# A change to a kernel

A Trainium2 kernel in raw Bass. Each change is traced through the code before it is run; then its result is given, and at the end why.

## The inputs

From the reference program:

~~~python
kernel_name = 'mk_seq_preln_d1_jaxref_r4_8678d0'
_drawn_inputs = setup_inputs
def setup_inputs(seed: int=0):
    np.random.seed(seed)
    _w = jnp.asarray
    def _L0_attn_setup():
        import math
        import jax, jax.numpy as jnp
        import numpy as np
        N_HEADS = 8
        EPS = 1e-05
        key = jax.random.key(seed)
        ks = jax.random.split(key, 5)
        B, L, D = (4, 512, 256)
        w_scale = 0.02
        return {'x': jax.random.normal(ks[0], (B, L, D), dtype=jnp.float32), 'Wq': jax.random.normal(ks[1], (D, D), dtype=jnp.float32) * w_scale, 'Wk': jax.random.normal(ks[2], (D, D), dtype=jnp.float32) * w_scale, 'Wv': jax.random.normal(ks[3], (D, D), dtype=jnp.float32) * w_scale, 'Wo': jax.random.normal(ks[4], (D, D), dtype=jnp.float32) * w_scale, 'gn_weight': jnp.ones((D,), dtype=jnp.float32), 'gn_bias': jnp.zeros((D,), dtype=jnp.float32)}
    _L0_attn_in = _L0_attn_setup()
    def _L0_ffn_setup():
        import jax, jax.numpy as jnp
        import numpy as np
        MAX_VAL = 100.0
        key = jax.random.key(seed)
        k1, k2, k3 = jax.random.split(key, 3)
        B, S, D_IN, D_OUT = (4, 2048, 256, 256)
        x = jax.random.normal(k1, (B, S, D_IN), dtype=jnp.float32)
        weights = jax.random.normal(k2, (D_OUT, D_IN), dtype=jnp.float32)
        scale = jnp.ones((D_OUT,), dtype=jnp.float32)
        bias = jax.random.normal(k3, (D_OUT,), dtype=jnp.float32)
        return {'x': x, 'weights': weights, 'scale': scale, 'bias': bias}
    _L0_ffn_in = _L0_ffn_setup()
    _d = {'L0_attn_x': _L0_attn_in['x'], 'L0_attn_Wq': _L0_attn_in['Wq'], 'L0_attn_Wk': _L0_attn_in['Wk'], 'L0_attn_Wv': _L0_attn_in['Wv'], 'L0_attn_Wo': _L0_attn_in['Wo'], 'L0_attn_gn_weight': _L0_attn_in['gn_weight'], 'L0_attn_gn_bias': _L0_attn_in['gn_bias'], 'L0_ffn_weights': _L0_ffn_in['weights'], 'L0_ffn_scale': _L0_ffn_in['scale'], 'L0_ffn_bias': _L0_ffn_in['bias']}
    _x0 = _d['L0_attn_x']
    _d['L0_attn_x'] = jax.random.normal(jax.random.fold_in(jax.random.key(seed), 1), (8, 512, 256), dtype=_x0.dtype)
    del _x0
    return _d
def setup_inputs(seed=0):
    import zlib
    import numpy as np
    out = dict(_drawn_inputs(seed))
    spreads = {'L0_attn_gn_weight': (1.0, 0.2),
     'L0_attn_gn_bias': (0.0, 0.298),
     'L0_ffn_scale': (1.0, 0.2)}
    factors = {}
    for name, (base, spread) in spreads.items():
        noise = np.random.default_rng([zlib.crc32(name.encode()), seed]).standard_normal(out[name].shape)
        drawn = base * np.exp(spread * noise) if base else spread * noise
        out[name] = jnp.asarray(drawn.astype(out[name].dtype))
    for name, factor in factors.items():
        out[name] = (out[name] * factor).astype(out[name].dtype)
    return out
~~~

## The kernel

This version passes the check below. Parts that the changes do not touch are left out, as marked.

~~~python
from contextlib import ExitStack
import numpy as np
import concourse.bass as bass
from concourse import mybir
F32 = mybir.dt.float32
F16 = mybir.dt.float16
ALU = mybir.AluOpType
ACT = mybir.ActivationFunctionType
P = 128
B = 8
L = 512
D = 256
H = 8
DH = D // H
KC = D // P
HG = P // DH
NT = L // P
EPS = 1e-5
MAX_VAL = 100.0
class Seq:
    def __init__(self, offset, turn=None):
        self.offset, self.turn = offset, turn
        self.parity = offset % 2
    def __add__(self, k):
        return Seq(self.offset + k, self.turn)
    def count(self, each, more=0):
        fixed = self.offset * each + more
        return fixed if self.turn is None else self.turn * (2 * each) + fixed
    def same_parity_count(self, each, more=0):
        fixed = self.offset // 2 * each + more
# ... lines 31 to 37 stand in the diff
    with ExitStack() as ctx:
        def sb(name, shape, dt=F32):
# ... lines 40 to 49 stand in the diff
        cols = sb("cols", [P, 4, KC])
        dq = sb("dq", [P, KC, L])
        dk = sb("dk", [P, KC, L])
        sq = sb("sq", [P, 4, P])
        ident, causal, same_head, head_avg = (sq[:, n, :] for n in range(4))
        neg_half = sb("neg_half", [P, NT])
        dve_gate, pool_gate = sb("dve_gate", [P, 1]), sb("pool_gate", [P, 1])
        xs = [sb(f"xs{p}", [P, NT, D]) for p in range(2)]
        st1 = sb("st1", [P, NT, 6])
        mv1 = sb("mv1", [P, NT, 2])
        nm1 = sb("nm1", [P, NT])
# ... lines 61 to 67 stand in the diff
        v = sb("v", [P, NT, D])
        probs = [sb(f"probs{p}", [P, HG, P]) for p in range(2)]
# ... lines 70 to 76 stand in the diff
        gve = sb("gve", [P, KC])
        grs = sb("grs", [P, KC])
        gscale = sb("gscale", [P, KC])
# ... lines 80 to 91 stand in the diff
        fT = sb("fT", [P, KC, L])
        clipped = sb("clipped", [P, NT, D])
# ... lines 94 to 103 stand in the diff
        state_ps = sem("state_ps")
        y_ps = sem("y_ps")
        xn2T_ps, ffn_ps, back_ps = sem("xn2T_ps"), sem("ffn_ps"), sem("back_ps")
        aggr1, ln1_st = sem("aggr1"), sem("ln1_st")
        q_sb, k_sb = sem("q_sb"), sem("k_sb")
        gn_st = sem("gn_st")
        x1_sb = sem("x1_sb")
# ... lines 111 to 126 stand in the diff
                odd = Seq(1, r)
                step(odd, True)
                step(odd + 1, True)
            step(Seq(B - 1), True, last=True)
            step(Seq(B), False, last=True)
        block = ctx.enter_context(nc.Block())
        @block.sync
        def _(sp):
            def load_x(s):
                if not s.is_(1):
                    sp.wait_ge(xn_ok, (s + -1).count(1))
# ... lines 138 to 151 stand in the diff
                    return
                prev = cur + -1
                if not last:
                    load_x(cur + 1)
                sp.wait_ge(res_ok, prev.count(1, 1 + FREE))
                sp.dma_start(out_v[prev.count(1)], res[prev.parity][:, :, :]).then_inc(stored[prev.parity], 16)
            steps(sp, step)
            for p in range(2):
                sp.wait_ge(stored[p], 16 * (B // 2) + FREE)
        @block.tensor
        def _(pe):
            def xn_transposes(s, kc):
                if kc == 0:
                    pe.wait_ge(xn_ok, s.count(1, 1))
# ... lines 166 to 192 stand in the diff
                    c = 2 * half + j
                    for g in range(KC):
                        mm = pe.transpose(ps[:, 2 + half, j * D + g * P:j * D + (g + 1) * P],
                                          kT[:, g, c * P:(c + 1) * P], ident)
                mm.then_inc(ktok_ps, 1)
            def scores(s, u):
                c, g = divmod(u, KC)
                for h in range(HG):
                    rows = slice(h * DH, (h + 1) * DH)
                    mm = pe.matmul(ps[:, h, 0:P], kT[rows, g, c * P:(c + 1) * P], qT[rows, g, c * P:(c + 1) * P],
                                   start=True, stop=True)
                mm.then_inc(scores_ps, 1)
            def update_state(s, c):
                if c == 0:
                    pe.wait_ge(v_sb, s.count(2, 2))
                else:
                    pe.wait_ge(state_sb, s.count(3, c))
                for g in range(KC):
                    mm = pe.matmul(ps[:, STATE, g * P:(g + 1) * P], ktok[:, c, g * P:(g + 1) * P],
                                   v[:, c, g * P:(g + 1) * P], start=(c == 0 and g == 0), stop=(c == NT - 2),
                                   skip_group_check=True)
                mm.then_inc(state_ps, 1)
            def outputs(s, u):
                c, g = divmod(u, KC)
                ys = ps[:, Y + g, c * P:(c + 1) * P]
# ... lines 218 to 221 left out
                              start=True, stop=False, skip_group_check=True)
                for h in range(HG):
# ... lines 224 to 234 stand in the diff
            def ffn(s, o):
                n = 0
                for part in (hi, lo):
                    for kc in range(KC):
                        mm = pe.matmul(ps[:, MISC, :], wsign[:, kc, o * P:(o + 1) * P], part[:, kc, :],
                                       start=(n == 0), stop=(n == 2 * KC - 1))
                        n += 1
                mm.then_inc(ffn_ps, 1)
            def back_transposes(s, half):
                for j in range(2):
                    t = 2 * half + j
                    for o in range(KC):
                        mm = pe.transpose(ps[:, MISC, j * D + o * P:j * D + (o + 1) * P],
                                          fT[:, o, t * P:(t + 1) * P], ident)
                mm.then_inc(back_ps, 1)
            def misc(n, cur, has_cur, last):
                prev = cur + -1
                has_prev = not (cur.is_(0))
                if n is None:
                    return
                if n < 2 and not last:
                    nxt = cur + 1
# ... lines 257 to 269 stand in the diff
                if n == 3:
                    pe.wait_ge(lo_sb, prev.count(2, 1))
                    xn2_transposes(prev, 1)
                if n == 4:
                    pe.wait_ge(lo_sb, prev.count(2, 2))
                    ffn(prev, 0)
                if n == 5:
                    pe.wait_ge(fT_sb, prev.count(2, 1))
                    ffn(prev, 1)
                if n == 6:
                    pe.wait_ge(fT_sb, prev.count(2, 2))
                    back_transposes(prev, 0)
# ... lines 282 to 312 stand in the diff
                    project_v(cur, 1)
                    pe.wait_ge(k_sb, cur.count(2, 2))
# ... lines 315 to 355 stand in the diff
            def ln_tile(j, src, st, aggr):
                dve.bn_stats(st[:, j, :], src[:, j, :]).then_inc(aggr, 1)
            def ln_sums(s, st, mv, nm, ve, aggr, done):
                dve.wait_ge(aggr, s.count(2 * NT, NT))
                dve.memset(dve_gate[:, :], 0.0)
                for j in range(NT):
                    dve.bn_aggr(mv[:, j, :], st[:, j, :]).then_inc(aggr, 1)
                dve.wait_ge(aggr, s.count(2 * NT, 2 * NT))
                dve.tensor_scalar(ve[:, :], mv[:, :, 1], EPS, None, ALU.add).then_inc(done, 1)
                dve.tensor_scalar(nm[:, :], mv[:, :, 0], -1.0, None, ALU.mult).then_inc(done, 1)
            def ln1(s):
                dve.wait_ge(x_in[s.parity], s.same_parity_count(16, 16))
                if not s.is_(0):
                    dve.wait_ge(xn_ok, s.count(1))
                for j in range(NT):
                    ln_tile(j, xs[s.parity], st1, aggr1)
                ln_sums(s, st1, mv1, nm1, ve1, aggr1, ln1_st)
            def ln2_tile(s, j):
# ... lines 374 to 420 stand in the diff
                                  causal.rearrange("p (a t) -> p a t", a=1).broadcast_to([P, HG, P]),
                                  ALU.mult).then_inc(masked, 1)
            def copy_state(s, c):
                dve.wait_ge(state_ps, s.count(3, c + 1))
# ... lines 425 to 430 stand in the diff
            def clip(s, half):
                dve.wait_ge(back_ps, s.count(2, half + 1))
                if half == 0 and not (s.is_(0)):
                    dve.wait_ge(res_ok, s.count(1, FREE))
                dve.tensor_scalar(clipped[:, 2 * half:2 * half + 2, :],
                                  ps[:, MISC, :].rearrange("p (j c) -> p j c", j=2),
                                  MAX_VAL, -MAX_VAL, ALU.min, ALU.max).then_inc(clip_sb, 1)
            def step(cur, has_cur, last=False):
                has_prev = not (cur.is_(0))
# ... lines 440 to 442 left out
                if has_cur:
                    decayed(cur, 0, 0, q_ps, dq, qT, q_sb)
                if has_prev:
                    gn_deviation(prev)
                if has_cur:
                    decayed(cur, 1, 0, q_ps, dq, qT, q_sb)
                if has_prev:
                    gn_variance(prev)
                    gn_affine(prev)
# ... lines 452 to 500 stand in the diff
                if has_cur:
                    act.wait_ge(x_in[cur.parity], cur.same_parity_count(16, 16))
                    if not (cur.is_(0) or cur.is_(1)):
                        act.wait_ge(res_ok, prev.count(1, FREE))
                    act.copy(x1[cur.parity][:, :, :], xs[cur.parity][:, :, :]).then_inc(x_copied, 1)
                if has_prev:
                    act.wait_ge(gn_st, prev.count(GN_STEPS, GN_STEPS))
                    for g in range(KC):
                        act.activation(yn[:, g, :], ps[:, Y + g, :], ACT.Identity, bias=gbias[:, g:g + 1],
                                       scale=gscale[:, g:g + 1]).then_inc(yn_sb, 1)
                if has_cur:
                    for half in range(2):
                        act.wait_ge(v_ps, cur.count(2, half + 1))
                        act.copy(v[:, 2 * half:2 * half + 2, :],
                                 ps[:, (MISC, STATE)[half], :].rearrange("p (j c) -> p j c", j=2)).then_inc(v_sb, 1)
                    for half in range(2):
                        act.wait_ge(ktok_ps, cur.count(2, half + 1))
                        act.copy(ktok[:, 2 * half:2 * half + 2, :],
# ... lines 519 to 526 stand in the diff
                    for o in range(KC):
# ... lines 528 to 535 stand in the diff
        def _(pool):
            pool.memset(neg_half[:, :], -0.5).then_inc(const_ok, 1)
# ... lines 538 to 572 stand in the diff
    ramp = np.linspace(start, stop, H).astype(np.float32)
    gamma = (np.float32(1.0) - np.exp(ramp)).astype(np.float64)
    power = np.arange(L) - L // 2
    by_head = gamma[:, None] ** power[None, :]
    decay_q = np.repeat(by_head, DH, axis=0).astype(np.float32)
    decay_k = np.repeat(1.0 / by_head, DH, axis=0).astype(np.float32)
    n = np.arange(P)
    same = (n[:, None] // DH) == (n[None, :] // DH)
    squares = np.stack([np.eye(P), n[:, None] <= n[None, :], same, same / DH]).astype(np.float32)
    return decay_q, decay_k, squares
def by_partition(vectors):
    return np.stack(vectors).reshape(len(vectors), KC, P).transpose(2, 0, 1)
def kernel(**inputs):
# ... lines 586 to 590 left out
    a = {k: _np.asarray(v) for k, v in inputs.items()}
# ... lines 592 to 598 stand in the diff
    }
# ... lines 600 to 602 left out
    build(nc, *aps, res)
    r = _run(nc, [given], core_ids=[0])
    return r.results[0]["res_out"]
~~~

## The check

Each version is built for the chip and then run in the instruction-level simulator with its race detector on. The run must end, and the outputs must be finite and agree with the reference within bounds. A version can fail by a data race, a semaphore race, a deadlock, NaN or inf, wrong values, a read of memory that it has not written, or a refusal by the build. The simulator fills memory that was never written with NaN and refuses most reads of bytes that still belong to an earlier tile. The race detector takes semaphore waits and drains, with what follows from them, as order. Queue order serves between TensorE's matmuls and transposes, except in the row-tile case below; on another engine it does not order a compute instruction's write after an earlier compute instruction's read, whatever the distance. It also counts as data races, when nothing orders them, two engines on one PSUM bank and 32-partition quadrant, reads included; two matmuls from different row tiles of one tiling mode into one bank and quadrant; and two Pool instructions in which different Q7 cores both read or both write the same 16 partitions, the cores being counted from each operand's start partition. A wait on an engine's compute instruction covers its earlier compute instructions. Most reads of SBUF or PSUM bytes last written under another tensor's name are refused, padding included.

## Change 1, to the kernel above

~~~diff
--- before.py
+++ after.py
@@ -31,7 +31,7 @@
         return fixed if self.turn is None else self.turn * each + fixed
     def is_(self, n):
         return self.turn is None and self.offset == n
-def build(nc, x, wq_t, wk_t, wv_t, wo_t, ffn_t, columns, decay_q, decay_k, squares, out):
+def build(nc, x, wq_n, wk_n, wv_n, wo_t, ffn_t, columns, decay_q, decay_k, squares, out):
     x_v = x.rearrange("b (j p) c -> b p j c", p=P)
     out_v = out.rearrange("b (j p) c -> b p j c", p=P)
     halves = lambda w: w.rearrange("(k p) n -> p k n", p=P)
@@ -40,10 +40,24 @@
             return ctx.enter_context(nc.sbuf_tensor(name, shape, dt))
         def sem(name):
             return ctx.enter_context(nc.semaphore(name))
-        wq = sb("wq", [P, KC, D])
-        wk = sb("wk", [P, KC, D])
-        wv = sb("wv", [P, KC, D])
+        wn = [sb(f"wn{m}", [P, KC, D]) for m in range(3)]
+        rowmax = sb("rowmax", [P, 3, KC])
+        rowinv = sb("rowinv", [P, 3, KC])
+        unscale = sb("unscale", [P, 3, KC])
+        unscale_v2 = sb("unscale_v2", [P, KC])
+        wscaled = [sb(f"wscaled{m}", [P, KC, D]) for m in range(3)]
+        w16 = [sb(f"w16_{m}", [P, 2, KC, D], F16) for m in range(3)]
+        w16T = [sb(f"w16T_{m}", [P, 2, KC, D], F16) for m in range(3)]
+        ident16 = sb("ident16", [P, P], F16)
         wo = sb("wo", [P, KC, D])
+        woscaled = sb("woscaled", [P, KC, D])
+        wo16 = sb("wo16", [P, 2, KC, D], F16)
+        reach = sb("reach", [P, 4])
+        reach_all = sb("reach_all", [P, 2])
+        reach_inv = sb("reach_inv", [P, 2])
+        gn_abs = sb("gn_abs", [P, 2, KC])
+        gn_cols = sb("gn_cols", [P, 2, KC])
+        out_scale = sb("out_scale", [P, 1])
         wf = sb("wf", [P, KC, D])
         wpos = sb("wpos", [P, KC, D])
         wsign = sb("wsign", [P, KC, D], F16)
@@ -61,7 +75,8 @@
         ve1 = sb("ve1", [P, NT])
         rs1 = sb("rs1", [P, NT])
         xn = sb("xn", [P, NT, D])
-        xnT = sb("xnT", [P, KC, L])
+        xh = sb("xh", [P, KC, L], F16)
+        xl = sb("xl", [P, KC, L], F16)
         qT = sb("qT", [P, KC, L])
         kT = sb("kT", [P, KC, L])
         ktok = sb("ktok", [P, NT, D])
@@ -70,7 +85,10 @@
         state = [sb(f"state{p}", [P, KC, P]) for p in range(2)]
         gst = sb("gst", [P, KC, 6])
         gmv = sb("gmv", [P, KC, 2])
+        gm = sb("gm", [P, KC])
+        gv = sb("gv", [P, KC])
         gmean = sb("gmean", [P, KC])
+        ga = sb("ga", [P, KC])
         gdev = sb("gdev", [P, KC])
         gdev2 = sb("gdev2", [P, KC])
         gz = sb("gz", [P, KC])
@@ -80,12 +98,15 @@
         gms = sb("gms", [P, KC])
         gbias = sb("gbias", [P, KC])
         yn = sb("yn", [P, KC, L])
+        yh = sb("yh", [P, KC, L], F16)
+        yl = sb("yl", [P, KC, L], F16)
         x1 = [sb(f"x1_{p}", [P, NT, D]) for p in range(2)]
         st2 = sb("st2", [P, NT, 6])
         mv2 = sb("mv2", [P, NT, 2])
         nm2 = sb("nm2", [P, NT])
         ve2 = sb("ve2", [P, NT])
         rs2 = sb("rs2", [P, NT])
+        nb2 = sb("nb2", [P, NT])
         xn2 = sb("xn2", [P, NT, D])
         hi = sb("hi", [P, KC, L], F16)
         lo = sb("lo", [P, KC, L], F16)
@@ -94,10 +115,12 @@
         res = [sb(f"res{p}", [P, NT, D]) for p in range(2)]
         ps = ctx.enter_context(nc.psum_tensor("ps", [P, 8, 512], F32))
         Y, STATE, MISC = 4, 6, 7
-        w_in = sem("w_in")
+        w_in, squares_in = sem("w_in"), sem("squares_in")
         x_in = [sem(f"x_in{p}") for p in range(2)]
         stored = [sem(f"stored{p}") for p in range(2)]
-        sign_step = sem("sign_step")
+        weight_in = [sem(f"weight_in{m}") for m in range(3)]
+        set_up, w16_ok, wT_ps, wT_sb = sem("set_up"), sem("w16_ok"), sem("wT_ps"), sem("wT_sb")
+        reach_ok, reach_max, wo_ok = sem("reach_ok"), sem("reach_max"), sem("wo_ok")
         xnT_ps, q_ps, k_ps, v_ps = sem("xnT_ps"), sem("q_ps"), sem("k_ps"), sem("v_ps")
         gn_ps, wo_ps, ktok_ps = sem("gn_ps"), sem("wo_ps"), sem("ktok_ps")
         scores_ps = sem("scores_ps")
@@ -111,16 +134,20 @@
         aggr2, ln2_st = sem("aggr2"), sem("ln2_st")
         masked = sem("masked")
         state_sb = sem("state_sb")
+        xl_sb, yh_sb, yl_sb = sem("xl_sb"), sem("yh_sb"), sem("yl_sb")
         lo_sb, clip_sb = sem("lo_sb"), sem("clip_sb")
-        xnT_sb, v_sb, yn_sb, ktok_sb = sem("xnT_sb"), sem("v_sb"), sem("yn_sb"), sem("ktok_sb")
+        xh_sb, v_sb, yn_sb, ktok_sb = sem("xh_sb"), sem("v_sb"), sem("yn_sb"), sem("ktok_sb")
         hi_sb, fT_sb = sem("hi_sb"), sem("fT_sb")
         const_ok, x_copied = sem("const_ok"), sem("x_copied")
-        rs1_ok, xn_ok, grs_ok, rs2_ok, xn2_ok, res_ok = (
-            sem(n) for n in ("rs1_ok", "xn_ok", "grs_ok", "rs2_ok", "xn2_ok", "res_ok"))
+        rs1_ok, xn_ok, grs_ok, rs2_ok, nb2_ok, xn2_ok, res_ok = (
+            sem(n) for n in ("rs1_ok", "xn_ok", "grs_ok", "rs2_ok", "nb2_ok", "xn2_ok", "res_ok"))
+        xn2b_ok = sem("xn2b_ok")
         UNITS = NT * KC
-        GN_STEPS = 13
+        GN_STEPS = 16
+        UNIT = 1024.0
+        FITS = 2.0 ** 14
         FREE = 1
-        N_W = 9 * 16
+        N_W = 5 * 16
         def steps(eng, step):
             step(Seq(0), True)
             with eng.Fori(0, (B - 2) // 2) as r:
@@ -138,14 +165,15 @@
                     sp.wait_ge(x_copied, (s + -1).count(1))
                 sp.dma_start(xs[s.parity][:, :, :], x_v[s.count(1)]).then_inc(x_in[s.parity], 16)
             sp.dma_start(xs[0][:, :, :], x_v[0]).then_inc(x_in[0], 16)
-            for sbuf, dram in ((sq, squares.rearrange("n p m -> p n m")), (wq, halves(wq_t)),
-                               (dq, halves(decay_q)), (wk, halves(wk_t)), (dk, halves(decay_k)),
-                               (wv, halves(wv_t)),
-                               (cols, columns)):
+            rows = lambda w: w.rearrange("(g p) n -> p g n", p=P)
+            sp.dma_start(wn[0][:, :, :], rows(wq_n)).then_inc(weight_in[0], 16)
+            sp.dma_start(sq[:, :, :], squares.rearrange("n p m -> p n m")).then_inc(squares_in, 16)
+            sp.dma_start(wn[1][:, :, :], rows(wk_n)).then_inc(weight_in[1], 16)
+            sp.dma_start(wn[2][:, :, :], rows(wv_n)).then_inc(weight_in[2], 16)
+            for sbuf, dram in ((dq, halves(decay_q)), (dk, halves(decay_k)), (cols, columns),
+                               (wo, halves(wo_t)), (wf, halves(ffn_t))):
                 sp.dma_start(sbuf[:, :, :], dram).then_inc(w_in, 16)
             sp.dma_start(xs[1][:, :, :], x_v[1]).then_inc(x_in[1], 16)
-            for sbuf, dram in ((wo, halves(wo_t)), (wf, halves(ffn_t))):
-                sp.dma_start(sbuf[:, :, :], dram).then_inc(w_in, 16)
             def step(cur, has_cur, last=False):
                 is_first = cur.is_(0)
                 if is_first:
@@ -166,27 +194,33 @@
                 for j in range(NT):
                     mm = pe.transpose(ps[:, MISC, j * P:(j + 1) * P], xn[:, j, kc * P:(kc + 1) * P], ident)
                 mm.then_inc(xnT_ps, 1)
-            def project_qk(s, w, bank, done):
-                for g in range(KC):
+            PARTS = ((0, 0), (0, 1), (1, 0))
+            def project_qk(s, m, bank, done, g):
+                n = 0
+                for pw, px in PARTS:
                     for kc in range(KC):
-                        mm = pe.matmul(ps[:, bank + g, :], w[:, kc, g * P:(g + 1) * P], xnT[:, kc, :],
-                                       start=(kc == 0), stop=(kc == KC - 1))
-                    mm.then_inc(done, 1)
-                    yield
+                        mm = pe.matmul(ps[:, bank + g, :], w16T[m][:, pw, kc, g * P:(g + 1) * P],
+                                       (xh, xl)[px][:, kc, :], start=(n == 0), stop=(n == 3 * KC - 1))
+                        n += 1
+                mm.then_inc(done, 1)
             def project_v(s, half):
                 bank = (MISC, STATE)[half]
                 for j in range(2):
-                    for kc in range(KC):
-                        t = 2 * half + j
-                        mm = pe.matmul(ps[:, bank, j * D:(j + 1) * D], xnT[:, kc, t * P:(t + 1) * P],
-                                       wv[:, kc, :], start=(kc == 0), stop=(kc == KC - 1))
+                    t, n = 2 * half + j, 0
+                    for px, pw in PARTS:
+                        for kc in range(KC):
+                            mm = pe.matmul(ps[:, bank, j * D:(j + 1) * D], (xh, xl)[px][:, kc, t * P:(t + 1) * P],
+                                           w16T[2][:, pw, kc, :], start=(n == 0), stop=(n == 3 * KC - 1))
+                            n += 1
                 mm.then_inc(v_ps, 1)
             def out_projection(s, half):
                 for j in range(2):
-                    t = 2 * half + j
-                    for kc in range(KC):
-                        mm = pe.matmul(ps[:, half, j * D:(j + 1) * D], yn[:, kc, t * P:(t + 1) * P],
-                                       wo[:, kc, :], start=(kc == 0), stop=(kc == KC - 1))
+                    t, n = 2 * half + j, 0
+                    for py, pw in PARTS:
+                        for kc in range(KC):
+                            mm = pe.matmul(ps[:, Y + half, j * D:(j + 1) * D], (yh, yl)[py][:, kc, t * P:(t + 1) * P],
+                                           wo16[:, pw, kc, :], start=(n == 0), stop=(n == 3 * KC - 1))
+                            n += 1
                 mm.then_inc(wo_ps, 1)
             def k_transposes(s, half):
                 for j in range(2):
@@ -224,11 +258,12 @@
                     mm = pe.matmul(ps[h * DH:(h + 1) * DH, Y + g, c * P:(c + 1) * P],
                                    v[:, c, g * P + h * DH:g * P + (h + 1) * DH], probs[u % 2][:, h, :],
                                    start=(c == 0), stop=True, skip_group_check=True)
-                if u == UNITS - 1:
+                if c == NT - 1:
                     mm.then_inc(y_ps, 1)
             def xn2_transposes(s, kc):
                 if kc == 0:
                     pe.wait_ge(xn2_ok, s.count(1, 1 + FREE))
+                    pe.wait_ge(xn2b_ok, s.count(1, 1))
                 for j in range(NT):
                     mm = pe.transpose(ps[:, MISC, j * P:(j + 1) * P], xn2[:, j, kc * P:(kc + 1) * P], ident)
                 mm.then_inc(xn2T_ps, 1)
@@ -257,13 +292,13 @@
                     if n == 0:
                         pe.wait_ge(v_sb, cur.count(2, 1))
                     else:
-                        pe.wait_ge(xnT_sb, nxt.count(2, 1))
+                        pe.wait_ge(xl_sb, nxt.count(2, 1))
                     xn_transposes(nxt, n)
                 if not has_prev:
                     return
                 if n == 2:
                     if not last:
-                        pe.wait_ge(xnT_sb, cur.count(2, 4))
+                        pe.wait_ge(xl_sb, cur.count(2, 4))
                     elif has_cur:
                         pe.wait_ge(v_sb, cur.count(2, 1))
                     xn2_transposes(prev, 0)
@@ -282,31 +317,30 @@
                 if n == 7:
                     pe.wait_ge(clip_sb, prev.count(2, 1 + FREE))
                     back_transposes(prev, 1)
-            MISC_AT = {1: 1, 2: None, 3: 2, 4: 3, 5: 4, 6: 5, 7: 6}
+            MISC_AT = (1, None, 2, 3, 4, 5, 6, 7)
             def step(cur, has_cur, last=False):
-                has_prev = not (cur.is_(0))
+                has_prev = not cur.is_(0)
                 prev = cur + -1
                 if has_cur:
-                    pe.wait_ge(xnT_sb, cur.count(2, 2))
+                    pe.wait_ge(xl_sb, cur.count(2, 2))
                     if has_prev:
                         pe.wait_ge(masked, cur.count(UNITS))
-                    q = project_qk(cur, wq, 0, q_ps)
-                    next(q)
-                if has_prev:
-                    pe.wait_ge(gn_st, prev.count(GN_STEPS, 4))
+                    for g in range(KC):
+                        project_qk(cur, 0, 0, q_ps, g)
+                if has_prev:
+                    pe.wait_ge(gn_st, prev.count(GN_STEPS, 6))
                     if not cur.is_(1):
                         pe.wait_ge(clip_sb, prev.count(2, FREE))
-                    pe.matmul(ps[:, MISC, 0:KC], head_avg, gmv[:, :, 0], start=True, stop=True).then_inc(gn_ps, 1)
-                if has_cur:
-                    next(q)
-                if has_prev:
-                    pe.wait_ge(gn_st, prev.count(GN_STEPS, 8))
+                    pe.matmul(ps[:, MISC, 0:KC], head_avg, gm[:, :], start=True, stop=True).then_inc(gn_ps, 1)
+                if has_cur:
+                    project_qk(cur, 1, 2, k_ps, 0)
+                if has_prev:
+                    pe.wait_ge(gn_st, prev.count(GN_STEPS, 10))
                     pe.matmul(ps[:, MISC, 0:KC], head_avg, gz[:, :], start=True, stop=True).then_inc(gn_ps, 1)
                 if has_cur:
-                    for _ in project_qk(cur, wk, 2, k_ps):
-                        pass
+                    project_qk(cur, 1, 2, k_ps, 1)
                     if has_prev:
-                        pe.wait_ge(gn_st, prev.count(GN_STEPS, 9))
+                        pe.wait_ge(gn_st, prev.count(GN_STEPS, 11))
                     project_v(cur, 0)
                     if has_prev:
                         pe.wait_ge(state_sb, cur.count(3))
@@ -315,41 +349,48 @@
                     for half in range(2):
                         k_transposes(cur, half)
                 if has_prev:
-                    pe.wait_ge(yn_sb, prev.count(2, 2))
-                    for half in range(2):
-                        if has_cur:
-                            pe.wait_ge(q_sb, cur.count(2, 1 + half))
-                        else:
-                            pe.wait_ge(masked, prev.count(UNITS, UNITS))
-                        out_projection(prev, half)
+                    if cur.is_(1):
+                        pe.wait_ge(wo_ok, 1)
+                    pe.wait_ge(yl_sb, prev.count(2, 2))
+                    out_projection(prev, 0)
+                if has_cur:
+                    pe.wait_ge(q_sb, cur.count(2, 2))
+                    pe.wait_ge(ktok_sb, cur.count(2, 2))
+                    scores(cur, 0)
+                if has_prev:
+                    out_projection(prev, 1)
                 if has_cur:
                     misc(0, cur, has_cur, last)
-                    pe.wait_ge(ktok_sb, cur.count(2, 2))
                     update_state(cur, 0)
-                    if has_prev:
-                        pe.wait_ge(x1_sb, prev.count(2, 2))
-                    else:
-                        pe.wait_ge(q_sb, 2)
-                    scores(cur, 0)
                     for u in range(UNITS):
                         c, g = divmod(u, KC)
-                        if g == 0 and 0 < c < NT - 1:
-                            update_state(cur, c)
-                        if u:
-                            misc(MISC_AT[u], cur, has_cur, last)
                         pe.wait_ge(masked, cur.count(UNITS, u + 1))
                         if u + 1 < UNITS:
                             scores(cur, u + 1)
+                        if has_prev and c == 0:
+                            pe.wait_ge(x1_sb, prev.count(2, 1 + g))
                         outputs(cur, u)
-                    misc(7, cur, has_cur, last)
+                        if g == 0 and 0 < c < NT - 1:
+                            update_state(cur, c)
+                        misc(MISC_AT[u], cur, has_cur, last)
                 else:
                     for n in range(2, 8):
                         misc(n, cur, has_cur, last)
-            pe.wait_ge(w_in, N_W)
-            xn_transposes(Seq(0), 0)
-            pe.wait_ge(xnT_sb, 1)
-            xn_transposes(Seq(0), 1)
-            pe.wait_ge(sign_step, 2)
+            pe.wait_ge(squares_in, 16)
+            for m in range(3):
+                pe.wait_ge(w16_ok, m + 1)
+                bank = ps[:, m, :].bitcast(F16).rearrange("p (h k d) -> p h k d", h=2, k=KC)
+                for part in range(2):
+                    for kc in range(KC):
+                        for g in range(KC):
+                            mm = pe.transpose(bank[:, part, kc, g * P:(g + 1) * P],
+                                              w16[m][:, part, g, kc * P:(kc + 1) * P], ident16[:, :])
+                mm.then_inc(wT_ps, 1)
+                if m == 0:
+                    xn_transposes(Seq(0), 0)
+                    pe.wait_ge(xl_sb, 1)
+                    xn_transposes(Seq(0), 1)
+            pe.wait_ge(wT_sb, 3)
             steps(pe, step)
         @block.vector
         def _(dve):
@@ -374,47 +415,57 @@
                 dve.wait_ge(x1_sb, s.count(2, 1 + j // 2))
                 if j == 0 and not s.is_(0):
                     dve.wait_ge(xn2_ok, s.count(1, FREE))
+                    dve.wait_ge(xn2T_ps, s.count(2, FREE))
                 ln_tile(j, x1[s.parity], st2, aggr2)
             def ln2_sums(s):
                 ln_sums(s, st2, mv2, nm2, ve2, aggr2, ln2_st)
             def decayed(s, g, bank, seen, table, dst, done):
                 dve.wait_ge(seen, s.count(2, g + 1))
                 dve.tensor_tensor(dst[:, g, :], ps[:, bank + g, :], table[:, g, :], ALU.mult).then_inc(done, 1)
+            def gn_row(s, g):
+                dve.wait_ge(y_ps, s.count(2, g + 1))
+                dve.bn_stats(gst[:, g, :], ps[:, Y + g, :]).then_inc(gn_st, 1)
             def gn_rows(s):
-                dve.wait_ge(y_ps, s.count(1, 1))
-                for g in range(KC):
-                    dve.bn_stats(gst[:, g, :], ps[:, Y + g, :]).then_inc(gn_st, 1)
                 dve.wait_ge(gn_st, s.count(GN_STEPS, 2))
                 dve.memset(dve_gate[:, :], 0.0)
                 for g in range(KC):
                     dve.bn_aggr(gmv[:, g, :], gst[:, g, :]).then_inc(gn_st, 1)
+                dve.wait_ge(gn_st, s.count(GN_STEPS, 4))
+                dve.tensor_tensor(gm[:, :], gmv[:, :, 0], unscale[:, 2, :], ALU.mult).then_inc(gn_st, 1)
+                dve.tensor_tensor(gv[:, :], gmv[:, :, 1], unscale_v2[:, :], ALU.mult).then_inc(gn_st, 1)
             def gn_deviation(s):
                 dve.wait_ge(gn_ps, s.count(2, 1))
-                dve.wait_ge(gn_st, s.count(GN_STEPS, 4))
+                dve.tensor_tensor(gdev[:, :], ps[:, MISC, 0:KC], gm[:, :], ALU.subtract).then_inc(gn_st, 1)
                 dve.tensor_copy(gmean[:, :], ps[:, MISC, 0:KC]).then_inc(gn_st, 1)
-                dve.wait_ge(gn_st, s.count(GN_STEPS, 5))
-                dve.tensor_tensor(gdev[:, :], gmv[:, :, 0], gmean[:, :], ALU.subtract).then_inc(gn_st, 1)
-                dve.wait_ge(gn_st, s.count(GN_STEPS, 6))
+                dve.wait_ge(gn_st, s.count(GN_STEPS, 8))
                 dve.tensor_tensor(gdev2[:, :], gdev[:, :], gdev[:, :], ALU.mult).then_inc(gn_st, 1)
-                dve.wait_ge(gn_st, s.count(GN_STEPS, 7))
-                dve.tensor_tensor(gz[:, :], gdev2[:, :], gmv[:, :, 1], ALU.add).then_inc(gn_st, 1)
+                dve.wait_ge(gn_st, s.count(GN_STEPS, 9))
+                dve.tensor_tensor(gz[:, :], gdev2[:, :], gv[:, :], ALU.add).then_inc(gn_st, 1)
             def gn_variance(s):
                 dve.wait_ge(gn_ps, s.count(2, 2))
                 dve.tensor_scalar(gve[:, :], ps[:, MISC, 0:KC], EPS, None, ALU.add).then_inc(gn_st, 1)
             def gn_affine(s):
                 dve.wait_ge(grs_ok, s.count(1, 1))
-                dve.tensor_tensor(gscale[:, :], grs[:, :], cols[:, 0, :], ALU.mult).then_inc(gn_st, 1)
-                dve.wait_ge(gn_st, s.count(GN_STEPS, 10))
-                dve.tensor_tensor(gms[:, :], gmean[:, :], gscale[:, :], ALU.mult).then_inc(gn_st, 1)
-                dve.wait_ge(gn_st, s.count(GN_STEPS, 11))
-                dve.tensor_tensor(gbias[:, :], cols[:, 1, :], gms[:, :], ALU.subtract).then_inc(gn_st, 2)
+                dve.tensor_tensor(ga[:, :], grs[:, :], gn_cols[:, 0, :], ALU.mult).then_inc(gn_st, 1)
+                dve.wait_ge(gn_st, s.count(GN_STEPS, 12))
+                dve.tensor_tensor(gscale[:, :], ga[:, :], unscale[:, 2, :], ALU.mult).then_inc(gn_st, 1)
+                dve.tensor_tensor(gms[:, :], gmean[:, :], ga[:, :], ALU.mult).then_inc(gn_st, 1)
+                dve.wait_ge(gn_st, s.count(GN_STEPS, 14))
+                dve.tensor_tensor(gbias[:, :], gn_cols[:, 1, :], gms[:, :], ALU.subtract).then_inc(gn_st, 2)
+            def split_yn(s):
+                for g in range(KC):
+                    dve.wait_ge(yn_sb, s.count(2, g + 1))
+                    dve.tensor_copy(yh[:, g, :], yn[:, g, :]).then_inc(yh_sb, 1)
+                for g in range(KC):
+                    dve.wait_ge(yh_sb, s.count(2, g + 1))
+                    dve.tensor_tensor(yl[:, g, :], yn[:, g, :], yh[:, g, :], ALU.subtract).then_inc(yl_sb, 1)
             def residual(s, half):
                 dve.wait_ge(wo_ps, s.count(2, half + 1))
                 if half == 0:
                     dve.wait_ge(x_copied, s.count(1, 1))
                 j = slice(2 * half, 2 * half + 2)
-                dve.tensor_tensor(x1[s.parity][:, j, :], ps[:, half, :].rearrange("p (j c) -> p j c", j=2),
-                                  x1[s.parity][:, j, :], ALU.add).then_inc(x1_sb, 1)
+                dve.scalar_tensor_tensor(x1[s.parity][:, j, :], ps[:, Y + half, :].rearrange("p (j c) -> p j c", j=2),
+                                         out_scale[:, :], x1[s.parity][:, j, :], ALU.mult, ALU.add).then_inc(x1_sb, 1)
             def mask(s, u):
                 dve.wait_ge(scores_ps, s.count(UNITS, u + 1))
                 dve.tensor_tensor(probs[u % 2][:, :, :], ps[:, 0:HG, 0:P],
@@ -425,6 +476,9 @@
                 dve.tensor_tensor(state[c % 2][:, :, :], ps[:, STATE, 0:KC * P].rearrange("p (g n) -> p g n", g=KC),
                                   same_head.rearrange("p (a t) -> p a t", a=1).broadcast_to([P, KC, P]),
                                   ALU.mult).then_inc(state_sb, 1)
+            def xn_low(s, kc):
+                dve.wait_ge(xh_sb, s.count(2, kc + 1))
+                dve.tensor_tensor(xl[:, kc, :], ps[:, MISC, :], xh[:, kc, :], ALU.subtract).then_inc(xl_sb, 1)
             def low_part(s, kc):
                 dve.wait_ge(hi_sb, s.count(2, kc + 1))
                 dve.tensor_tensor(lo[:, kc, :], ps[:, MISC, :], hi[:, kc, :], ALU.subtract).then_inc(lo_sb, 1)
@@ -452,49 +506,103 @@
                 if has_cur:
                     for g in range(KC):
                         decayed(cur, g, 2, k_ps, dk, kT, k_sb)
+                if has_prev:
+                    split_yn(prev)
                 if not last:
                     ln1(cur + 1)
                 if has_prev:
                     residual(prev, 0)
-                    ln2_tile(prev, 0)
+                if not has_cur:
                     residual(prev, 1)
-                if has_cur:
-                    for u in range(UNITS):
-                        c, g = divmod(u, KC)
-                        mask(cur, u)
-                        if g == 0 and c < NT - 1:
-                            copy_state(cur, c)
-                        if has_prev:
-                            if u == 0:
-                                ln2_tile(prev, 1)
-                                ln2_tile(prev, 2)
-                            if u == 1:
-                                ln2_tile(prev, 3)
-                                ln2_sums(prev)
-                            if u in (3, 4):
-                                low_part(prev, u - 3)
-                            if u == 7:
-                                clip(prev, 0)
-                                clip(prev, 1)
-                else:
-                    for j in range(1, NT):
+                    for j in range(NT):
                         ln2_tile(prev, j)
                     ln2_sums(prev)
                     low_part(prev, 0)
                     low_part(prev, 1)
                     clip(prev, 0)
                     clip(prev, 1)
+                    return
+                for u in range(UNITS):
+                    c, g = divmod(u, KC)
+                    mask(cur, u)
+                    if g == 0 and c < NT - 1:
+                        copy_state(cur, c)
+                    if u == 0:
+                        if has_prev:
+                            residual(prev, 1)
+                        if not last:
+                            xn_low(cur + 1, 0)
+                        if has_prev:
+                            ln2_tile(prev, 0)
+                    if u == 1:
+                        if not last:
+                            xn_low(cur + 1, 1)
+                        if has_prev:
+                            for j in range(1, NT):
+                                ln2_tile(prev, j)
+                            ln2_sums(prev)
+                    if u in (3, 4) and has_prev:
+                        low_part(prev, u - 3)
+                    if u == 7:
+                        gn_row(cur, 0)
+                        if has_prev:
+                            clip(prev, 0)
+                            clip(prev, 1)
+                        gn_row(cur, 1)
             ln1(Seq(0))
+            chain = [0]
+            def after(ins):
+                chain[0] += 1
+                ins.then_inc(set_up, 1)
+                dve.wait_ge(set_up, chain[0])
+            dve.wait_ge(squares_in, 16)
+            after(dve.tensor_copy(ident16[:, :], ident))
+            for m in range(3):
+                dve.wait_ge(weight_in[m], 16)
+                after(dve.tensor_reduce(rowmax[:, m, :], wn[m][:, :, :], mybir.AxisListType.X, ALU.max,
+                                        apply_absolute_value=True))
+                after(dve.tensor_scalar(unscale[:, m, :], rowmax[:, m, :], 1e-30, 1.0 / UNIT, ALU.max, ALU.mult))
+                after(dve.reciprocal(rowinv[:, m, :], unscale[:, m, :]))
+                for g in range(KC):
+                    ins = dve.tensor_scalar(wscaled[m][:, g, :], wn[m][:, g, :], rowinv[:, m, g:g + 1], None,
+                                            ALU.mult)
+                after(ins)
+                after(dve.tensor_copy(w16[m][:, 0, :, :], wscaled[m][:, :, :]))
+                dve.tensor_tensor(w16[m][:, 1, :, :], wscaled[m][:, :, :], w16[m][:, 0, :, :],
+                                  ALU.subtract).then_inc(w16_ok, 1)
+                if m == 0:
+                    xn_low(Seq(0), 0)
+                    xn_low(Seq(0), 1)
             dve.wait_ge(w_in, N_W)
-            dve.tensor_scalar(wpos[:, :, :], wf[:, :, :], 0.0, 2.0, ALU.is_ge, ALU.mult).then_inc(sign_step, 1)
-            dve.wait_ge(sign_step, 1)
-            dve.tensor_scalar(wsign[:, :, :], wpos[:, :, :], -1.0, None, ALU.add).then_inc(sign_step, 1)
+            after(dve.tensor_tensor(unscale_v2[:, :], unscale[:, 2, :], unscale[:, 2, :], ALU.mult))
+            for table, m in ((dq, 0), (dk, 1)):
+                for g in range(KC):
+                    ins = dve.tensor_scalar(table[:, g, :], table[:, g, :], unscale[:, m, g:g + 1], None, ALU.mult)
+            after(ins)
+            after(dve.tensor_reduce(reach[:, 0:1], wo[:, :, :], mybir.AxisListType.XY, ALU.max,
+                                    apply_absolute_value=True))
+            after(dve.tensor_scalar(gn_abs[:, :, :], cols[:, 0:2, :], -1.0, None, ALU.mult))
+            after(dve.tensor_tensor(gn_abs[:, :, :], gn_abs[:, :, :], cols[:, 0:2, :], ALU.max))
+            after(dve.scalar_tensor_tensor(reach[:, 2:4], gn_abs[:, 0, :], float(L * DH) ** 0.5, gn_abs[:, 1, :],
+                                           ALU.mult, ALU.add))
+            dve.tensor_reduce(reach[:, 1:2], reach[:, 2:4], mybir.AxisListType.X, ALU.max).then_inc(reach_ok, 1)
+            dve.wait_ge(reach_max, 1)
+            after(dve.tensor_scalar(reach_all[:, :], reach_all[:, :], 1e-30, None, ALU.max))
+            after(dve.reciprocal(reach_inv[:, :], reach_all[:, :]))
+            after(dve.tensor_scalar(out_scale[:, :], reach_all[:, 0:1], reach_all[:, 1:2], 1.0 / (UNIT * FITS),
+                                    ALU.mult, ALU.mult))
+            after(dve.tensor_scalar(woscaled[:, :, :], wo[:, :, :], reach_inv[:, 0:1], UNIT, ALU.mult, ALU.mult))
+            after(dve.tensor_scalar(gn_cols[:, :, :], cols[:, 0:2, :], reach_inv[:, 1:2], FITS, ALU.mult, ALU.mult))
+            after(dve.tensor_copy(wo16[:, 0, :, :], woscaled[:, :, :]))
+            after(dve.tensor_tensor(wo16[:, 1, :, :], woscaled[:, :, :], wo16[:, 0, :, :], ALU.subtract))
+            after(dve.tensor_scalar(wpos[:, :, :], wf[:, :, :], 0.0, 2.0, ALU.is_ge, ALU.mult))
+            dve.tensor_scalar(wsign[:, :, :], wpos[:, :, :], -1.0, None, ALU.add).then_inc(wo_ok, 1)
             steps(dve, step)
         @block.scalar
         def _(act):
-            def copy_xnT(s, kc):
+            def copy_xh(s, kc):
                 act.wait_ge(xnT_ps, s.count(2, kc + 1))
-                act.copy(xnT[:, kc, :], ps[:, MISC, :]).then_inc(xnT_sb, 1)
+                act.copy(xh[:, kc, :], ps[:, MISC, :]).then_inc(xh_sb, 1)
             def step(cur, has_cur, last=False):
                 has_prev = not (cur.is_(0))
                 prev = cur + -1
@@ -519,8 +627,15 @@
                                  ps[:, 2 + half, :].rearrange("p (j c) -> p j c", j=2)).then_inc(ktok_sb, 1)
                 if not last:
                     for kc in range(KC):
-                        copy_xnT(cur + 1, kc)
-                if has_prev:
+                        copy_xh(cur + 1, kc)
+                if has_prev:
+                    act.wait_ge(nb2_ok, prev.count(1, 1))
+                    if not prev.is_(0):
+                        act.wait_ge(xn2T_ps, prev.count(2, FREE))
+                    for j in range(NT // 2, NT):
+                        ins = act.activation(xn2[:, j, :], x1[prev.parity][:, j, :], ACT.Identity,
+                                             bias=nb2[:, j:j + 1], scale=rs2[:, j:j + 1])
+                    ins.then_inc(xn2b_ok, 1)
                     for kc in range(KC):
                         act.wait_ge(xn2T_ps, prev.count(2, kc + 1 + FREE))
                         act.copy(hi[:, kc, :], ps[:, MISC, :]).then_inc(hi_sb, 1)
@@ -528,8 +643,13 @@
                         act.wait_ge(ffn_ps, prev.count(2, o + 1))
                         act.activation(fT[:, o, :], ps[:, MISC, :], ACT.Identity, bias=cols[:, 3, o:o + 1],
                                        scale=cols[:, 2, o:o + 1]).then_inc(fT_sb, 1)
-            for kc in range(KC):
-                copy_xnT(Seq(0), kc)
+            for m in range(3):
+                act.wait_ge(wT_ps, m + 1)
+                act.copy(w16T[m][:, :, :, :].rearrange("p h k d -> p (h k d)"),
+                         ps[:, m, :].bitcast(F16)).then_inc(wT_sb, 1)
+                if m == 0:
+                    for kc in range(KC):
+                        copy_xh(Seq(0), kc)
             act.wait_ge(w_in, N_W)
             steps(act, step)
         @block.gpsimd
@@ -538,35 +658,46 @@
             for done in (res_ok, xn2_ok, xn2T_ps, clip_sb, *stored):
                 pool.sem_inc(done, FREE)
             pool.wait_ge(const_ok, 1)
-            def normalize(s, src, nm, ve, rs, dst, st, rs_ok, done, used, free=0):
-                pool.wait_ge(st, s.count(2, 2))
-                pool.tensor_tensor(rs[:, :], ve[:, :], neg_half[:, :], ALU.pow).then_inc(rs_ok, 1)
-                pool.wait_ge(rs_ok, s.count(1, 1))
-                if not (s.is_(0)):
-                    pool.wait_ge(used, s.count(2, free))
+            def norm1(s):
+                pool.wait_ge(ln1_st, s.count(2, 2))
+                pool.tensor_tensor(rs1[:, :], ve1[:, :], neg_half[:, :], ALU.pow).then_inc(rs1_ok, 1)
+                pool.wait_ge(rs1_ok, s.count(1, 1))
+                if not s.is_(0):
+                    pool.wait_ge(xnT_ps, s.count(2))
                 pool.tensor_tensor(pool_gate[:, :], neg_half[:, 0:1], neg_half[:, 0:1], ALU.add)
                 for j in range(NT):
-                    ins = pool.tensor_scalar(dst[:, j, :], src[:, j, :], nm[:, j:j + 1], rs[:, j:j + 1],
+                    ins = pool.tensor_scalar(xn[:, j, :], xs[s.parity][:, j, :], nm1[:, j:j + 1], rs1[:, j:j + 1],
                                              ALU.add, ALU.mult)
-                ins.then_inc(done, 1)
-            def norm1(s):
-                normalize(s, xs[s.parity], nm1, ve1, rs1, xn, ln1_st, rs1_ok, xn_ok, xnT_ps)
+                ins.then_inc(xn_ok, 1)
+            def norm2(s):
+                pool.wait_ge(ln2_st, s.count(2, 2))
+                pool.tensor_tensor(rs2[:, :], ve2[:, :], neg_half[:, :], ALU.pow).then_inc(rs2_ok, 1)
+                pool.wait_ge(rs2_ok, s.count(1, 1))
+                if not s.is_(0):
+                    pool.wait_ge(xn2T_ps, s.count(2, FREE))
+                pool.tensor_tensor(nb2[:, :], nm2[:, :], rs2[:, :], ALU.mult).then_inc(nb2_ok, 1)
+                for j in range(NT // 2):
+                    ins = pool.tensor_scalar(xn2[:, j, :], x1[s.parity][:, j, :], nm2[:, j:j + 1], rs2[:, j:j + 1],
+                                             ALU.add, ALU.mult)
+                ins.then_inc(xn2_ok, 1)
             def step(cur, has_cur, last=False):
                 has_prev = not (cur.is_(0))
                 prev = cur + -1
                 if has_prev:
-                    pool.wait_ge(gn_st, prev.count(GN_STEPS, 9))
+                    pool.wait_ge(gn_st, prev.count(GN_STEPS, 11))
                     pool.tensor_tensor(grs[:, :], gve[:, :], neg_half[:, 0:KC], ALU.pow).then_inc(grs_ok, 1)
                 if not last:
                     norm1(cur + 1)
                 if has_prev:
-                    normalize(prev, x1[prev.parity], nm2, ve2, rs2, xn2, ln2_st, rs2_ok, xn2_ok, xn2T_ps, FREE)
+                    norm2(prev)
                     pool.wait_ge(clip_sb, prev.count(2, 2 + FREE))
                     if not prev.is_(0):
                         pool.wait_ge(stored[prev.parity], prev.same_parity_count(16, FREE))
                     pool.tensor_tensor(res[prev.parity][:, :, :], clipped[:, :, :], x1[prev.parity][:, :, :],
                                        ALU.add).then_inc(res_ok, 1)
             norm1(Seq(0))
+            pool.wait_ge(reach_ok, 1)
+            pool.partition_all_reduce(reach_all[:, :], reach[:, 0:2], P, bass.bass_isa.ReduceOp.max).then_inc(reach_max, 1)
             steps(pool, step)
 def constants():
     start, stop = np.log(1.0 / 32.0), np.log(1.0 / 512.0)
@@ -592,7 +723,7 @@
     decay_q, decay_k, squares = constants()
     given = {
         "x": a["L0_attn_x"],
-        "wq_t": a["L0_attn_Wq"].T, "wk_t": a["L0_attn_Wk"].T, "wv_t": a["L0_attn_Wv"].T,
+        "wq": a["L0_attn_Wq"], "wk": a["L0_attn_Wk"], "wv": a["L0_attn_Wv"],
         "wo_t": a["L0_attn_Wo"].T, "ffn_t": a["L0_ffn_weights"].T,
         "columns": by_partition([a["L0_attn_gn_weight"], a["L0_attn_gn_bias"], a["L0_ffn_scale"], a["L0_ffn_bias"]]),
         "decay_q": decay_q, "decay_k": decay_k, "squares": squares,
~~~

### Trace

1. Hunks in order.
 - Signature and allocations: `wn`, `wscaled`, `w16`, `w16T`, `ident16`, `wo16`, the `reach*` and `gn_cols` columns and `out_scale` appear. `xnT` becomes fp16 `xh`/`xl`. `gm`, `gv`, `ga`, `yh`, `yl` and `nb2` are added.
 - Semaphores: `GN_STEPS` goes from 13 to 16 and `N_W` from 9 to 5 loads.
 - SP: the q, k and v weights and `sq` move to their own semaphores.
 - PE: three-part fp16 projections. `out_projection` writes banks 4 and 5 instead of 0 and 1. `y_ps` counts two per sequence. The unit loop is reordered, and a weight-transpose preamble uses banks 0 to 2.
 - DVE: GroupNorm steps, `split_yn`, `residual` with a scale, `xn_low`, `gn_row` and the setup chain.
 - ACT: `copy_xh`, half of `xn2`, and the `w16T` copies. Pool: `norm1`, `norm2` and `partition_all_reduce`. Host: untransposed q, k and v weights.

2. Space. The additions are a few dozen KiB per partition (each fp32 `[P, KC, D]` is 2 KiB, `yh` and `yl` 2 KiB each) beside four-KiB tensors, far under the roughly 208 KiB usable.

3. Setup. `w_in` carries dq, dk, cols, wo and wf: 5 × 16 = 80 = `N_W`. Each DVE step in `after` waits for its own `set_up` value, so the read-after-write pairs (`rowmax`→`unscale`→`rowinv`→`wscaled`→`w16`) are ordered. For m=0: PE waits `w16_ok` 1, which covers `ident16`, and fills bank 0 (2×2×256 fp16 = 2 KiB exactly). ACT copies it, then waits `xnT_ps`. PE transposes xn after `xn_ok` 1. ACT writes xh 0, DVE writes xl 0, PE passes `xl_sb` 1. No cycle: DVE has issued `w16_ok` before `xn_low`. `wT_sb` 3 precedes any projection into banks 0 to 2.

4. Are the fp16 transposes legal? A transpose writes the input dtype uncast to PSUM. The Trainium skill's PSUM page says 2-byte elements are written in pairs as one word; runs here are 128 elements at unit step on aligned starts, so each lands correctly.

5. Pool reduction. `reach[:, 0:2]` is written by DVE, its last column with `reach_ok`, which covers the first. Pool waits `reach_ok`, and DVE waits `reach_max` before touching `reach_all`. Pool's earlier `norm1(Seq(0))` depends only on DVE's `ln1(Seq(0))`, issued before. The operands are SBUF.

6. Does PE read `wo16` early? The guard is `if cur.is_(1): pe.wait_ge(wo_ok, 1)`, but `is_` demands `turn is None`, while sequence 1 is `Seq(1, r)`. That guard never fires. PE still does `pe.wait_ge(yl_sb, prev.count(2, 2))`, and `yl` is written by DVE inside `steps`, after `wo16` and `wsign`. A wait on an engine's compute instruction covers its earlier compute instructions, so the reads are ordered anyway.

7. The same property affects `prev.is_(0)`: for `Seq(0, r)` at r=0 it is false, so the new waits run. `xn2T_ps` ≥ 0 + FREE = 1 is met by `pool.sem_inc`. PE's own increments follow `xn2_ok`, which Pool raises later, so no other increment can meet that 1 first.

8. GroupNorm count: rows 2, aggr 4, gm and gv 6, gdev and gmean 8, gdev2 9, gz 10, gve 11, ga 12, gscale and gms 14, gbias +2 = 16. PE waits 6 and 10; `project_v(cur, 0)` and Pool wait 11; ACT waits 16. `gn_deviation` has no direct wait for `gm`, but `gn_ps` follows PE's wait for 6. All agree. MISC is reused only after `gdev` and `gmean` have read it (8 < 10).

9. Y banks. `outputs(6)` raises `y_ps` 1 and `gn_row(cur, 0)` reads bank 4 while `outputs(7)` writes bank 5, so no collision. `out_projection` writes 4 and 5 after `yl_sb` 2, hence after both ACT reads. `outputs(cur, 0)` waits `x1_sb` 1 and `outputs(cur, 1)` waits 2, so both residual reads are past.

10. Banks 0 to 3 at `scores(cur, 0)`: `q_sb` 2 frees 0 and 1, `ktok_sb` 2 frees 2 and 3. Later scores follow `masked`.

11. State order. `update_state` now comes after `outputs`; the first lines of `outputs` are left out. Does `outputs(2)` see state[0]? PE waits `masked` 3, and DVE issues `copy_state(0)` before mask(2). `outputs(4)` and `outputs(6)` are covered likewise. `copy_state(2)` overwrites state[0] after `state_ps` 3, which follows `outputs(2)` and `outputs(3)` in PE order.

12. Deadlock in a middle trip. DVE: mask 0, copy_state 0, residual 1, xn_low 0. PE: scores 0, out_projection 1, misc 0, update_state 0, then `masked` 1, scores 1, `x1_sb` 1, outputs 0, misc 1 (`xl_sb` 1). Each need is issued earlier on its partner. DVE's xn_low 1 needs misc 1, already issued. ln2 sums at u=1 feed Pool and ACT before misc(2). `copy_state(2)` precedes `low_part(prev, 1)`, and PE issues `update_state(cur, 2)` before misc(4), so that closes. At u=7, `clip` waits on misc(6) and misc(7). In step 8 both residuals follow directly.

13. The `xn2` split. ACT reads `nb2`, `rs2` and `x1`. Pool rewrites `rs2` before its `xn2T_ps` wait; is ACT's last read past? `ln2_st` follows `ln2_tile`'s new `dve.wait_ge(xn2T_ps, s.count(2, FREE))`, and PE's transposes waited `xn2b_ok`. Ordered. `nb2` follows Pool's own `xn2T_ps` wait. ACT's later overwrite of `x1` waits `res_ok`, downstream of `xn2b_ok`.

14. fp16 operands. `xh` is rewritten only after `xnT_ps` of the next sequence, behind all projections. `yh` and `yl` are rewritten after `wo_ps` 2. `yn` is rewritten by ACT after `gn_st` 16 of the next sequence, behind DVE's subtracts.

15. Values. Rows scale to 1024, undone in dq and dk, in `gm` and `gv` (squared), and in `gscale`. `yn` is bounded by 2^14 through sqrt(512·32)=128 times the weight plus bias, under fp16's limit. `out_scale` = reach0·reach1/(1024·2^14) undoes both. Dropping only low×low leaves a tiny error. The row index of `unscale` (g, p) matches the output channel. `residual` has one PSUM input, which is legal.

16. The riskiest accesses are PE's read of `wo16`, closed by the `yl_sb` wait despite the dead guard, and Pool's rewrite of `rs2`, closed by the added `xn2T_ps` wait. What remains is builder acceptance of the reduction calls. The forecast is that the version passes.

Verdict before the run: it passes the check (chance of passing: 77 in 100).

### Result

The version passed the check.

## Why change 1 passed

A near version failed with a semaphore race:

~~~text
SemaphoreRace: DVE (I-1163) waits for semaphore $100 w_in >= 16, which can be met by SP (I-54) (incremented it to 16) and also by SP (I-61) (incremented it to 96): on hardware the wait may pass after either.
~~~

From that version to this one (the hunks that bear on the fault; 3 others are left out):

~~~diff
--- before.py
+++ after.py
@@ -116,5 +116,5 @@
         ps = ctx.enter_context(nc.psum_tensor("ps", [P, 8, 512], F32))
         Y, STATE, MISC = 4, 6, 7
-        w_in = sem("w_in")
+        w_in, squares_in = sem("w_in"), sem("squares_in")
         x_in = [sem(f"x_in{p}") for p in range(2)]
         stored = [sem(f"stored{p}") for p in range(2)]
@@ -148,5 +148,5 @@
         FITS = 2.0 ** 14
         FREE = 1
-        N_W = 6 * 16
+        N_W = 5 * 16
         def steps(eng, step):
             step(Seq(0), True)
@@ -168,5 +168,5 @@
             rows = lambda w: w.rearrange("(g p) n -> p g n", p=P)
             sp.dma_start(wn[0][:, :, :], rows(wq_n)).then_inc(weight_in[0], 16)
-            sp.dma_start(sq[:, :, :], squares.rearrange("n p m -> p n m")).then_inc(w_in, 16)
+            sp.dma_start(sq[:, :, :], squares.rearrange("n p m -> p n m")).then_inc(squares_in, 16)
             sp.dma_start(wn[1][:, :, :], rows(wk_n)).then_inc(weight_in[1], 16)
             sp.dma_start(wn[2][:, :, :], rows(wv_n)).then_inc(weight_in[2], 16)
@@ -554,5 +556,5 @@
                 ins.then_inc(set_up, 1)
                 dve.wait_ge(set_up, chain[0])
-            dve.wait_ge(w_in, 16)
+            dve.wait_ge(squares_in, 16)
             after(dve.tensor_copy(ident16[:, :], ident))
             for m in range(3):
~~~

The near version broke at the first DVE setup read: `dve.tensor_copy(ident16[:, :], ident)` needs only the `sq` load, while the other setup loads may still be in flight.

In this version `sq` alone raises `squares_in`, so `dve.wait_ge(squares_in, 16)` can be met only by that load. Five other loads (dq, dk, cols, wo and wf) share `w_in`, and every printed wait on it is for `N_W = 5 * 16` = 80, the full total, so none can be met early by a subset.

The near version put `sq` on `w_in` as well, six loads and 96 in all, yet DVE waited for 16. The message says I-54 (to 16) or I-61 (to 96) can meet that wait, so 16 does not prove that `sq` landed. The printed lines that differ are the new `squares_in`, its increment and DVE wait, and `N_W` from 6 to 5.

The deciding rule is in the message. The Trainium skill's DMA page supports it: DMAs from one issuing engine do not complete in order, and DMAs in flight on one semaphore can fill each other's count. The passing kernel before change 1 waited on PE for all nine loads before its first transposes.

The simulator's pass leaves the chip unproved; no run of this version on a chip is shown.

The trace in hindsight. By step 16 the forecast rested on the closures of steps 6 and 13. Step 3 counted 5 × 16 = 80 = `N_W` and so showed that the `w_in` wait takes all its increments. It did not ask why `sq` has a semaphore of its own, which is what the near version's failure turns on.

The result agrees with the closures of steps 6 and 13 under the race detector, and with step 16's remaining doubt: the build accepted the reduction calls. Step 11 noted that the first lines of `outputs` are left out.

To carry over. When a change makes an engine wait for one early DMA out of several, check that this DMA has a semaphore of its own, or that the increment of every DMA sharing it that the wait does not count is ordered after the wait or after the increments that it counts.
